# A change to a kernel

A Trainium2 kernel in Tile. Each change is traced through the code before it is run; then its result is given, and at the end why.

## The inputs

The reference program's inputs, by name, type and shape:

~~~text
L0_attn_x: float32 [16, 256, 256]
L0_attn_wq_codes: float32 [256, 2048]
L0_attn_wq_scales: float32 [8, 2048]
L0_attn_bq: float32 [2048]
L0_attn_wk_codes: float32 [256, 2048]
L0_attn_wk_scales: float32 [8, 2048]
L0_attn_bk: float32 [2048]
L0_attn_wv_codes: float32 [256, 2048]
L0_attn_wv_scales: float32 [8, 2048]
L0_attn_bv: float32 [2048]
L0_attn_wo_codes: float32 [2048, 256]
L0_attn_wo_scales: float32 [64, 256]
L0_attn_bo: float32 [256]
L0_ffn_gate_weight: float32 [64, 256]
L0_ffn_Wg: float32 [64, 176, 256]
L0_ffn_Wu: float32 [64, 176, 256]
L0_ffn_Wd: float32 [64, 256, 176]
L0_ffn_Sg: float32 [352, 256]
L0_ffn_Su: float32 [352, 256]
L0_ffn_Sd: float32 [256, 352]
~~~

## The kernel

This version passes the check below. Parts that the changes do not touch are left out, as marked.

~~~python
import math
from contextlib import ExitStack
import concourse.bass as bass
import concourse.tile as tile
from concourse import mybir
from concourse._compat import with_exitstack
from concourse.masks import make_identity, make_upper_triangular
F32 = mybir.dt.float32
F32R = mybir.dt.float32r
I32 = mybir.dt.int32
U32 = mybir.dt.uint32
AF = mybir.ActivationFunctionType
ALU = mybir.AluOpType
AX = mybir.AxisListType
PSUM = bass.MemoryType.PSUM
P = 128
B, S, D = 16, 256, 256
NH, HD = 16, 128
FEAT = NH * HD
T = B * S
NC = T // P
DC = D // P
# ... lines 23 to 25 left out
E, M, CAP, K = 64, 176, 96, 6
NG, TG, GS = 8, 3, 8
MH = M // 2
MS = 352
EPS = 1e-5
SC = 1.0 / math.sqrt(HD)
FLOOR = -87.3
EG = 4
CG = 4
MS_CH = [(0, 128), (128, 128), (256, 96)]
RW = D + 16
# ... lines 37 to 44 stand in the diff
    nc = tc.nc
    x_v = x.rearrange("(c p) d -> p c d", p=P)
    out_v = out.rearrange("(c p) d -> p c d", p=P)
    dram = ctx.enter_context(tc.tile_pool(name="dram", bufs=1, space=bass.MemoryType.DRAM))
    h_d = dram.tile([T, D], F32, name="h_d")
    hT_d = dram.tile([P, NC // CG, DC, CG * P], F32, name="hT_d")
    ovT_d = dram.tile([E, T], F32, name="ovT_d")
    buf_d = dram.tile([E * CAP, RW], F32, name="buf_d")
    y_ds = [dram.tile([T + CAP, D], F32, name=f"y{i}_d") for i in range(NY)]
    keep = ctx.enter_context(tc.tile_pool(name="keep", bufs=1))
    xs = keep.tile([P, NC, D], F32, name="xs")
    lastt = keep.tile([P, E], F32, name="lastt")
    ident = keep.tile([P, P], F32, name="ident")
    eps_t = keep.tile([P, 1], F32, name="eps_t")
    nc.vector.memset(eps_t, EPS)
    make_identity(nc, ident)
    def layer_stats(pool, src, n, tag, out):
        st = pool.tile([P, n, 6], F32, tag=f"{tag}st", name=f"{tag}st")
        mv = pool.tile([P, n, 2], F32, tag=f"{tag}mv", name=f"{tag}mv")
        for c in range(n):
            nc.vector.bn_stats(st[:, c, :], src[:, c, :])
            nc.vector.bn_aggr(mv[:, c, :], st[:, c, :])
            if c == 1 and n > 2:
                yield
        sd = pool.tile([P, n], F32, tag=f"{tag}sd", name=f"{tag}sd")
        rs = pool.tile([P, n], F32, tag=f"{tag}rs", name=f"{tag}rs")
        nc.scalar.activation(sd, mv[:, :, 1], AF.Sqrt, bias=eps_t)
        nc.vector.reciprocal(rs, sd)
        out[:] = mv, rs
        yield
    def attention(split):
        wt = F32R if split else F32
        nm_ = "a" if split else "b"
        ph1, ph0 = ExitStack(), ExitStack()
        rc = ph0.enter_context(tc.tile_pool(name="rc" + nm_, bufs=1, side="right"))
        psm = ph0.enter_context(tc.tile_pool(name="psm" + nm_, bufs=2, side="right", space=PSUM, reuse_waits="tile"))
        rt = None
        wp = ph1.enter_context(tc.tile_pool(name="wp" + nm_, bufs=1))
        cp = ph1.enter_context(tc.tile_pool(name="cp" + nm_, bufs=1))
        at = ph1.enter_context(tc.tile_pool(name="at" + nm_, bufs=2))
        ps = ph1.enter_context(tc.tile_pool(name="ps" + nm_, bufs=2, space=PSUM))
# ... lines 86 to 90 left out
        nc.vector.tensor_scalar(ones, tri0, 0.0, 1.0, ALU.mult, ALU.add)
# ... lines 92 to 94 left out
        nc.gpsimd.iota(base, [[CAP, E]], base=1, channel_multiplier=0, allow_small_or_imprecise_dtypes=True)
        tokid = rc.tile([P, NC], F32, name="tokid")
        nc.gpsimd.iota(tokid, [[P, NC]], base=0, channel_multiplier=1, allow_small_or_imprecise_dtypes=True)
        toki = rc.tile([P, NC], I32, name="toki")
        nc.gpsimd.iota(toki, [[P, NC]], base=0, channel_multiplier=1)
# ... lines 100 to 105 left out
        wk2 = stage.enter_context(tc.tile_pool(name="wk2" + nm_, bufs=2, side="right"))
# ... lines 107 to 110 left out
        from0 = wk2.tile([NR, HPG * P], F32, tag="scale", name="from0", bufs=4)
        nc.vector.tensor_scalar(from0, under, 0.0, None, ALU.is_ge)
        nc.vector.scalar_tensor_tensor(
            sel.rearrange("r k p -> r (k p)"), under, float(QB), from0, ALU.is_lt, ALU.mult
        )
        zero = cp.tile([P, 256], F32, name="zero")
        empty = cp.tile([CAP, RW], F32, name="empty")
        nc.gpsimd.memset(empty[:, D:RW], 0.0)
        nc.gpsimd.iota(empty[:, D : D + 1].bitcast(I32), [[0, 1]], base=T, channel_multiplier=1)
        nc.gpsimd.memset(empty[:, ME : ME + K], -1.0)
        FW = HPG * HD
        views = {
# ... lines 123 to 125 left out
            "wo": (wo.rearrange("(h p) d -> p h d", p=P), so),
        }
        ws, fetched = {}, {}
# ... lines 129 to 133 left out
        def fetch(nm, j):
            codes, scales = piece_of(nm, j)
            a, f = codes.shape[1] // 2, codes.shape[2]
            s = wk2.tile([NR, FW], F32, tag="scale", name=f"s{nm}{j}", bufs=4)[0 : scales.shape[0], 0:f]
            nc.sync.dma_start(s, scales)
            cs = []
            for i in range(2):
                c = wk2.tile([P, a, f], F32, tag="codes", name=f"c{nm}{j}_{i}", bufs=7)
                nc.sync.dma_start(c, codes[:, i * a : (i + 1) * a, :])
                cs.append(c.rearrange("p a f -> p (a f)"))
            fetched[nm, j] = cs, s
        def make_piece(nm, j, on_path):
            n, f = (HPG, D) if nm == "wo" else (DC, FW)
            ws[nm, j] = wp.tile([P, n, f], wt, tag=f"{nm}{j}", name=f"{nm}{j}")
            w = ws[nm, j].rearrange("p a f -> p (a f)")
            cs, s = fetched.pop((nm, j))
            r = s.shape[0]
            if split:
                sr = wk2.tile([NR, FW], F32R, tag="sr", name=f"sr{nm}{j}", bufs=1)[0:r, 0:f]
                nc.scalar.copy(sr, s)
                s = sr
            for i in range(2):
                half = slice(i * FW, (i + 1) * FW)
# ... lines 157 to 217 left out
        def in_stats(c0, n, finish=True):
            for c in range(c0, c0 + n):
                st = at.tile([P, 6], F32, tag="inst", name=f"inst{c}")
# ... lines 221 to 228 left out
        def norm_in(b):
            xn = at.tile([P, 2, D], F32, tag="xn", name=f"xn{b}")
            for c in range(2):
                n = 2 * b + c
                nc.vector.tensor_scalar(
                    xn[:, c, :], xs[:, n, :], in_mv[:, n, 0:1], in_rs[:, n : n + 1], ALU.subtract, ALU.mult
# ... lines 235 to 240 left out
            nc.scalar.copy(xnT[b][0], pt)
            if split:
                nc.vector.tensor_tensor(xnT[b][1], pt, xnT[b][0].bitcast(F32), ALU.subtract)
        vs = {}
        def project_v(b, j, c):
            if c == 0:
                vs[b, j] = at.tile([P, 2, FW], F32, tag="v", name=f"v{b}_{j}", bufs=2)
            pv = psm.tile([P, FW], F32, tag="misc", name=f"pv{b}_{j}_{c}")
            terms = [(x, dc) for dc in range(DC) for x in xnT[b]]
            for i, (x, dc) in enumerate(terms):
                nc.tensor.matmul(
                    pv, lhsT=x[:, dc, c * P : (c + 1) * P], rhs=ws["wv", j][:, dc, :],
                    start=i == 0, stop=i == len(terms) - 1,
                )
            nc.scalar.copy(vs[b, j][:, c, :], pv)
        qks, pexp, pT, oT = {}, {}, {}, {}
        marks = []
        def project_qk(b, h):
            j, o = h // HPG, (h % HPG) * HD
            pq = ps.tile([P, 2, S], F32, tag="qk", name=f"pq{b}_{h}")
            for m, w in enumerate((ws["wq", j], ws["wk", j])):
                terms = [(x, dc) for dc in range(DC) for x in xnT[b]]
                for i, (x, dc) in enumerate(terms):
# ... lines 264 to 267 left out
            qk = at.tile([P, 2, S], F32, tag="qk", name=f"qk{b}_{h}", bufs=3)
            marks[0:] = [nc.vector.tensor_tensor(qk, pq, bqk_t[:, h, :].unsqueeze(2).to_broadcast([P, 2, S]), ALU.add)]
            qks[b, h] = qk
        def scores(b, h):
            qk = qks.pop((b, h))
            sc = ps.tile([P, 2, S], F32, tag="sc", name=f"sc{b}_{h}")
            for c in range(2):
                nc.tensor.matmul(sc[:, c, :], lhsT=qk[:, 0, c * P : (c + 1) * P], rhs=qk[:, 1, :], start=True, stop=True)
            nm = at.tile([P, 2], F32, tag="nm", name=f"nm{b}_{h}")
            nc.vector.tensor_reduce(nm, sc, AX.X, ALU.max, negate=True)
            nms = at.tile([P, 2], F32, tag="nms", name=f"nms{b}_{h}")
            nc.vector.tensor_scalar_mul(nms, nm, SC)
            pe = at.tile([P, 2, S], F32, tag="pe", name=f"pe{b}_{h}", bufs=3)
            ssum = at.tile([P, 2], F32, tag="ssum", name=f"ssum{b}_{h}")
            for c in range(2):
                nc.scalar.activation(
                    pe[:, c, :], sc[:, c, :], AF.Exp, bias=nms[:, c : c + 1], scale=SC, accum_out=ssum[:, c : c + 1]
                )
            rs = at.tile([P, 2], F32, tag="rsum", name=f"rsum{b}_{h}")
            nc.vector.reciprocal(rs, ssum)
            for c in range(2):
                nc.vector.tensor_scalar_mul(pe[:, c, :], pe[:, c, :], rs[:, c : c + 1])
            pexp[b, h] = pe
        def turn(b, h):
            pe = pexp.pop((b, h))
            pt = ps.tile([P, 2, S], F32, tag="pt", name=f"pt{b}_{h}", bufs=1)
# ... lines 294 to 296 left out
            pT[b, h] = at.tile([P, 2, S], F32, tag="pT", name=f"pT{b}_{h}")
            nc.scalar.copy(pT[b, h], pt)
        def weigh(b, h):
            if h == 0:
                oT[b] = parts_of(at, [P, NH, S], "oT", f"oT{b}", 1)
            t = pT.pop((b, h))
            v, o = vs[b, h // HPG], (h % HPG) * HD
            po = ps.tile([P, S], F32, tag="o", name=f"po{b}_{h}", bufs=1)
            for kc in range(2):
                nc.tensor.matmul(po, lhsT=v[:, kc, o : o + HD], rhs=t[:, kc, :], start=kc == 0, stop=kc == 1)
            nc.vector.tensor_scalar_add(oT[b][0][:, h, :], po, bv_t[:, h : h + 1])
            if split:
                nc.vector.scalar_tensor_tensor(
                    oT[b][1][:, h, :], po, bv_t[:, h : h + 1], oT[b][0][:, h, :].bitcast(F32), ALU.add, ALU.subtract
                )
        att = {}
        def project_out(b):
            g = b // 2
            if b % 2 == 0:
                att[g] = rt.tile([P, CG, D], F32, tag="att", name=f"att{g}", bufs=1)
            o = oT.pop(b)
            for c in range(2):
                pp = psm.tile([P, D], F32, tag="misc", name=f"pp{b}_{c}")
                terms = [(x, h) for h in range(NH) for x in o]
                for i, (x, h) in enumerate(terms):
                    nc.tensor.matmul(
                        pp, lhsT=x[:, h, c * P : (c + 1) * P], rhs=ws["wo", h // HPG][:, h % HPG, :],
                        start=i == 0, stop=i == len(terms) - 1,
                    )
                nc.vector.tensor_tensor(att[g][:, (b % 2) * 2 + c, :], pp, bo_t, ALU.add)
        def last_tokens():
# ... lines 328 to 330 left out
            nc.vector.tensor_reduce(lf, pl, AX.X, ALU.max)
            li = rt.tile([E, 1], I32, name="li")
            nc.vector.tensor_copy(li, lf)
            hl = rt.tile([E, D], F32, name="hl")
            nc.gpsimd.indirect_dma_start(
                out=hl, out_offset=None, in_=h_d[:, :],
                in_offset=bass.IndirectOffsetOnAxis(ap=li[:, 0:1], axis=0),
                bounds_check=T - 1, oob_is_err=False,
            )
            hls.append(hl)
        hls = []
        def put_last():
            ins = nc.gpsimd.dma_start(buf_d.rearrange("(e c) d -> e c d", c=CAP)[:, CAP - 1, 0:D], hls[0])
            tc.declare_no_dep(ins.ins, group="scatter" + nm_, reason="the scatters fill no last slot")
            tc.add_to_no_dep_group("scatter" + nm_, ins.ins)
# ... lines 346 to 351 stand in the diff
                    yield range(c, c + 2)
            def tile_of(*shape, dt=F32, tag, bufs=1):
                t = rt.tile([P, CG * shape[0], *shape[1:]], dt, tag=tag, name=f"{tag}{c0}", bufs=bufs)
                return t[:, 0 : n * shape[0]]
# ... lines 356 to 362 stand in the diff
                for c in cs:
                    nc.vector.tensor_scalar(
                        a[:, c, :], a[:, c, :], mv[:, c, 0:1], rs[:, c : c + 1], ALU.subtract, ALU.mult
                    )
                if fine:
                    yield
            x1 = xs[:, c0 : c0 + n, :]
            nc.vector.tensor_add(x1, x1, a)
            yield
# ... lines 372 to 378 stand in the diff
                for c in cs:
                    nc.vector.tensor_scalar(
                        h[:, c, 0:D], x1[:, c, :], mv[:, c, 0:1], rs[:, c : c + 1], ALU.subtract, ALU.mult
                    )
                if fine and cs[0] == 0:
                    yield
            nc.gpsimd.dma_start(h_d.rearrange("(c p) d -> p c d", p=P)[:, c0 : c0 + n, :], h[:, :, 0:D])
            nc.vector.tensor_copy(h[:, :, D].bitcast(I32), toki[:, c0 : c0 + n])
            nc.vector.memset(h[:, :, MW + K : RW], 0.0)
            yield
            hT = rt.tile([P, DC, CG * P], F32, tag="hT", name=f"hT{c0}")[:, :, 0 : n * P]
            for dc in range(DC):
                pt = psm.tile([P, n * P], F32, tag="misc", name=f"hp{c0}_{dc}")
                for c in range(n):
                    nc.tensor.transpose(pt[:, c * P : (c + 1) * P], h[:, c, dc * P : (dc + 1) * P], ident)
                nc.scalar.copy(hT[:, dc, :], pt)
            nc.scalar.dma_start(hT_d[:, g, :, c1 * P : (c1 + n) * P], hT)
            yield
            pl = psm.tile([P, n, E], F32, tag="misc", name=f"pl{c0}")
            for c in range(n):
                for dc in range(DC):
                    nc.tensor.matmul(
                        pl[:, c, :], lhsT=hT[:, dc, c * P : (c + 1) * P], rhs=gate_t[:, dc, :],
                        start=dc == 0, stop=dc == DC - 1,
                    )
            mx = tile_of(1, tag="mx")
            nc.vector.tensor_reduce(mx, pl, AX.X, ALU.max)
            z = tile_of(1, E, tag="z")
# ... lines 407 to 418 stand in the diff
            gv = tile_of(1, 8, tag="gv")
            gi = tile_of(1, 8, dt=U32, tag="gi")
            for cs in halves():
                for c in cs:
                    nc.vector.max(gv[:, c, :], gm[:, c, :])
                    nc.vector.max_index(gi[:, c, :], gv[:, c, :], gm[:, c, :])
                if fine:
                    yield
            gf = tile_of(1, TG, tag="gf")
            nc.vector.tensor_copy(gf, gi[:, :, 0:TG])
            go = tile_of(1, TG, NG, tag="go")
            nc.vector.tensor_tensor(
                go, iota[:, 0:NG].unsqueeze(1).unsqueeze(1).to_broadcast([P, n, TG, NG]),
                gf.unsqueeze(3).to_broadcast([P, n, TG, NG]), ALU.is_equal,
            )
            gk = tile_of(1, NG, tag="gk")
            nc.vector.tensor_reduce(gk, go.rearrange("p c k g -> p c g k"), AX.X, ALU.add)
            gb = tile_of(1, NG, tag="gb")
            nc.vector.tensor_scalar(gb, gk, -FLOOR, FLOOR, ALU.mult, ALU.add)
            if fine:
                yield
            key = tile_of(1, E, tag="key")
            key4 = key.rearrange("p c (g s) -> p (c g) s", s=GS)
            nc.vector.scalar_tensor_tensor(
                key4, z.rearrange("p c (g s) -> p (c g) s", s=GS), FLOOR,
                gk.rearrange("p c g -> p (c g)").unsqueeze(2).to_broadcast([P, n * NG, GS]), ALU.max, ALU.mult,
            )
            nc.vector.tensor_tensor(
                key4, key4, gb.rearrange("p c g -> p (c g)").unsqueeze(2).to_broadcast([P, n * NG, GS]), ALU.add
            )
            yield
            kv = tile_of(1, 8, tag="kv")
            ki = tile_of(1, 8, dt=U32, tag="ki")
            for cs in halves():
                for c in cs:
                    nc.vector.max(kv[:, c, :], key[:, c, :])
# ... lines 455 to 466 stand in the diff
            nc.vector.tensor_tensor(
                oh, iota.unsqueeze(1).to_broadcast([P, n * 2, E]), k2.unsqueeze(2).to_broadcast([P, n * 2, E]), ALU.is_equal
            )
            oh4 = oh.rearrange("p (c k) e -> p c k e", k=2)
            if fine:
                yield
            for c in range(n):
                nc.vector.match_replace(key[:, c, :], kv[:, c, :], key[:, c, :], 1.0)
            if fine:
                yield
            mk = tile_of(1, E, dt=F32R, tag="mk")
# ... lines 478 to 484 stand in the diff
                nc.vector.tensor_add(runs[:, c + 1, :], runs[:, c, :].bitcast(F32), mkf[:, c, :])
                nc.vector.scalar_tensor_tensor(
                    lastt, mkf[:, c, :], tokid[:, c0 + c : c0 + c + 1], lastt, ALU.mult, ALU.max
                )
                if fine and c == 1:
                    yield
            nc.vector.tensor_copy(run, runs[:, n, :].bitcast(F32))
            pp = psm.tile([P, n, E], F32, tag="misc", name=f"pos{c0}")
            nc.tensor.matmul(pp, lhsT=ones, rhs=runs[:, 0:n, :], start=True, stop=False)
            nc.tensor.matmul(pp, lhsT=tri, rhs=mk, start=False, stop=True)
            pos = tile_of(1, E, tag="key")
# ... lines 496 to 501 stand in the diff
            num = tile_of(1, E, tag="z")
            nc.vector.tensor_tensor(num, pos, base.unsqueeze(1).to_broadcast([P, n, E]), ALU.add)
            nc.vector.tensor_tensor(num, num, low, ALU.mult)
            if fine:
                yield
            sv = tile_of(1, 8, tag="sv")
            for c in range(n):
                nc.vector.max(sv[:, c, :], num[:, c, :])
            ov = tile_of(1, 8, tag="ov")
            nc.vector.tensor_scalar(ov, sv, 0.0, far, ALU.is_equal, ALU.mult)
            si = tile_of(1, 8, dt=I32, tag="si", bufs=2)
            nc.vector.scalar_tensor_tensor(si, ov, -1.0, sv, ALU.add, ALU.add)
            for c in range(n):
                for k in range(K):
                    ins = nc.gpsimd.indirect_dma_start(
                        out=buf_d[:, :],
                        out_offset=bass.IndirectOffsetOnAxis(ap=si[:, c, k : k + 1], axis=0),
                        in_=h[:, c, :], in_offset=None,
                        bounds_check=E * CAP - 1, oob_is_err=False,
                    )
                    tc.declare_no_dep(ins.ins, group="scatter" + nm_, reason="no two write one row within the bound")
                    tc.add_to_no_dep_group("scatter" + nm_, ins.ins)
            if final:
                put_last()
            yield
            wov = tile_of(1, E, tag="z")
            nc.vector.tensor_tensor(wov, mkf, low, ALU.subtract)
            nc.vector.tensor_tensor(ez, ez, zr.unsqueeze(2).to_broadcast([P, n, E]), ALU.mult)
            nc.vector.tensor_tensor(wov, wov, ez, ALU.mult)
            pt = psm.tile([E, n * P], F32, tag="misc", name=f"wovp{c0}")
            for c in range(n):
                nc.tensor.transpose(pt[:, c * P : (c + 1) * P], wov[:, c, :], ident)
            yield
            ovT = rt.tile([P, DC, CG * P], F32, tag="hT", name=f"ovT{c0}")[0:E, 0, 0 : n * P]
            nc.scalar.copy(ovT, pt)
            nc.scalar.dma_start(ovT_d[:, c0 * P : (c0 + n) * P], ovT)
        def check_codes(n):
            todo = [(nm, j, i) for nm in views for j in range(NPC) for i in range(2)]
            if chks:
                nc.vector.tensor_tensor(bits, bits, chks.pop(), ALU.bitwise_or)
            if n < len(todo):
                nm, j, i = todo[n]
                codes = piece_of(nm, j)[0]
                a = codes.shape[1] // 2
                t = rt.tile([P, a, codes.shape[2]], F32, tag="chk", name=f"chk{nm}{j}_{i}")
                nc.sync.dma_start(t, codes[:, i * a : (i + 1) * a, :])
                chks.append(t.rearrange("p a f -> p (a f)").bitcast(I32))
        chks = []
        def find_bits():
# ... lines 551 to 553 left out
            nc.vector.tensor_reduce(f2[:, 0:1], bits, AX.X, ALU.max)
            nc.vector.tensor_reduce(f2[:, 1:2], sc_bits.rearrange("p a b -> p (a b)"), AX.X, ALU.max)
            f1 = cp.tile([P, 1], F32, name="f1")
            nc.vector.tensor_reduce(f1, f2, AX.X, ALU.max)
# ... lines 558 to 560 left out
            nc.vector.tensor_reduce(ff, pf, AX.X, ALU.max)
# ... lines 562 to 574 left out
        for i in range(n + 4):
            if i < n:
                b, h = steps[i]
                if later and later[0][0] == i:
                    make_piece(*later.pop(0)[1:], False)
                    if not later:
                        stage.close()
                        rt = ph0.enter_context(
                            tc.tile_pool(name="rt" + nm_, bufs=1, side="right", reuse_waits="tile")
                        )
                if 2 <= i < 8 or 18 <= i < 10 + NC:
                    with tc.issue_after(marks[0].ins):
                        in_stats(i if i < 8 else i - 10, 1, i in (7, 9 + NC))
# ... lines 588 to 598 left out
                project_v(bb, hh // HPG, (i % HPG) // 2)
            if 2 <= i <= n + 1:
                turn(*steps[i - 2])
            if i >= 4 and i % NH == 3:
                bb = i // NH - 1
                project_out(bb)
                if bb == B - 2:
                    routing.append(route(2 * bb, 2))
                elif bb % 2 == 1 and bb < B - 1:
                    routing.append(route(2 * bb - 2, CG))
            if 3 <= i <= n + 2:
# ... lines 610 to 618 stand in the diff
            for _ in r:
                pass
        ph1.close()
        return flag, route(NC - 2, 2), ph0
    def ffn(nm_, last_route, ph0):
        EN = mybir.EngineType
        ph2, ph3, ph4 = ExitStack(), ExitStack(), ExitStack()
        cp = ph2.enter_context(tc.tile_pool(name="cp2" + nm_, bufs=1, reuse_waits="tile"))
        ep = ph2.enter_context(tc.tile_pool(name="ep" + nm_, bufs=2, reuse_waits="tile"))
        ewp = ph3.enter_context(tc.tile_pool(name="ewp" + nm_, bufs=EWB, reuse_waits="tile"))
        ps = ph2.enter_context(tc.tile_pool(name="ps2" + nm_, bufs=2, space=PSUM, reuse_waits="tile"))
        eids = cp.tile([CAP, E], F32, name="eids")
        nc.gpsimd.iota(eids, [[1, E]], base=0, channel_multiplier=0, allow_small_or_imprecise_dtypes=True)
        last = cp.tile([CAP, 1], F32, name="last")
        nc.gpsimd.iota(last, [[0, 1]], base=0, channel_multiplier=1, allow_small_or_imprecise_dtypes=True)
        nc.vector.tensor_scalar(last, last, float(CAP - 1), None, ALU.is_equal)
        ol = cp.tile([E, D], F32, name="ol")
        sg_t = cp.tile([P, DC, MS], F32, name="sg_t")
        nc.sync.dma_start(sg_t, sgT.rearrange("(c p) m -> p c m", p=P))
        su_t = cp.tile([P, DC, MS], F32, name="su_t")
        nc.sync.dma_start(su_t, suT.rearrange("(c p) m -> p c m", p=P))
        sd_t = cp.tile([P, len(MS_CH), D], F32, name="sd_t")
        for i, (m0, m) in enumerate(MS_CH):
            nc.sync.dma_start(sd_t[0:m, i, :], sdT[m0 : m0 + m, :])
        hTs, aTs, gus = {}, {}, {}
# ... lines 644 to 659 stand in the diff
                aTs[g] = ep.tile([P, len(MS_CH), CG * P], F32, tag="aT", name=f"aT{g}")
            pg, pu = gus.pop((g, i))
            sg = ep.tile([P, CG * P], F32, tag="ssg", name=f"ssg{g}_{i}")
            nc.scalar.activation(sg[0:m, :], pg[0:m, :], AF.Silu)
            nc.vector.tensor_mul(aTs[g][0:m, i, :], sg[0:m, :], pu[0:m, :])
        def shared_out(po, g, c, start, stop):
            for i, (m0, m) in enumerate(MS_CH):
                nc.tensor.matmul(
# ... lines 668 to 681 stand in the diff
            w_g = ewp.tile([P, EG, DC, M], F32, tag="wg", name=f"wg{g}")
            nc.sync.dma_start(w_g, wg[:, g * EG : (g + 1) * EG])
            w_u = ewp.tile([P, EG, DC, M], F32, tag="wu", name=f"wu{g}")
            nc.sync.dma_start(w_u, wu[:, g * EG : (g + 1) * EG])
            w_d = ewp.tile([MH, EG, 2, D], F32, tag="wd", name=f"wd{g}")
# ... lines 687 to 712 stand in the diff
                pass
        ph0.close()
        xp = ph4.enter_context(tc.tile_pool(name="xp" + nm_, bufs=2, side="right", reuse_waits="tile"))
# ... lines 716 to 722 stand in the diff
            nc.vector.tensor_tensor(
                eq, bn[:, :, ME : ME + K],
                eids[:, g * EG : (g + 1) * EG].unsqueeze(2).to_broadcast([CAP, EG, K]), ALU.is_equal,
            )
            nc.vector.tensor_tensor(eq, eq, bn[:, :, MW : MW + K], ALU.mult)
            wcs[g] = xp.tile([CAP, EG], F32, tag="wc", name=f"wc{g}")
            nc.vector.tensor_reduce(wcs[g], eq, AX.X, ALU.add)
            nc.vector.tensor_scalar_add(wcs[g], wcs[g], last[:, 0:1])
        def rows_turn(e):
            bn, j = bns[e // EG], e % EG
            pt = pst.tile([P, DC, CAP], F32, tag="t", name=f"bp{e}")
            for dc in range(DC):
                nc.tensor.transpose(pt[:, dc, :], bn[:, j, dc * P : (dc + 1) * P], ident[0:CAP, 0:CAP])
            bTs[e] = xp.tile([P, DC, CAP], F32, tag="bT", name=f"bT{e}", bufs=3)
            nc.vector.tensor_copy(bTs[e], pt)
        def expert_in(e):
            g, j = e // EG, e % EG
            bT = bTs.pop(e)
            pg = ps.tile([CAP, 2, M], F32, tag="a", name=f"pg{e}", bufs=4)
            for m in range(2):
                for dc in range(DC):
                    nc.tensor.matmul(
                        pg[:, m, :], lhsT=bT[:, dc, :], rhs=wts[g][m][:, j, dc, :], start=dc == 0, stop=dc == DC - 1
                    )
            sg = xp.tile([CAP, M], F32, tag="sg", name=f"sg{e}")
            nc.scalar.activation(sg, pg[:, 0, :], AF.Silu)
            return sg, pg
        def expert_mul(e, sg, pg):
            prods[e] = xp.tile([CAP, M], F32, tag="prod", name=f"prod{e}")
            nc.vector.tensor_mul(prods[e], sg, pg[:, 1, :])
        def expert_turn(e):
            a = prods.pop(e)
            pt = pst.tile([MH, 2, CAP], F32, tag="t", name=f"ap{e}")
            for mc in range(2):
                nc.tensor.transpose(pt[:, mc, :], a[:, mc * MH : (mc + 1) * MH], ident[0:CAP, 0:CAP])
            acts[e] = xp.tile([MH, 2, CAP], F32, tag="act", name=f"act{e}")
            nc.vector.tensor_copy(acts[e], pt)
        def expert_out(e):
            g, j = e // EG, e % EG
            if j == 0:
                obs[g] = xp.tile([CAP, EG, D], F32, tag="ob", name=f"ob{g}", bufs=3)
            a = acts.pop(e)
            po = ps.tile([CAP, D], F32, tag="o", name=f"eo{e}")
            for mc in range(2):
# ... lines 767 to 779 stand in the diff
            rows_turn(0)
# ... lines 781 to 922 stand in the diff
    more = nc.values_load(flag[0:1, 0:1], min_val=0, max_val=1)
    with tc.If(more != 0):
        _, r, ph0 = attention(False)
        ffn("b", r, ph0)
def kernel(**inputs):
    import numpy as np
    import concourse.bacc as bacc
    from concourse.bass_utils import run_bass_kernel_spmd
    a = {k: np.asarray(v) for k, v in inputs.items()}
    A, F = "L0_attn_", "L0_ffn_"
    def experts_in(w):
        return w.reshape(E, M, DC, P).transpose(3, 0, 2, 1)
    arrays = {
        "x": a[A + "x"].reshape(T, D),
# ... lines 937 to 939 left out
        "wo": a[A + "wo_codes"], "so": a[A + "wo_scales"],
# ... lines 941 to 946 left out
        "wd": a[F + "Wd"].reshape(E, D, 2, MH).transpose(3, 0, 2, 1),
# ... lines 948 to 951 left out
    args = [
        nc.dram_tensor(k, v.shape, mybir.dt.from_np(v.dtype), kind="ExternalInput").ap() for k, v in arrays.items()
    ]
    args.append(nc.dram_tensor("out", (T, D), F32, kind="ExternalOutput").ap())
# ... lines 956 to 958 left out
    return r.results[0]["out"].reshape(B, S, D)
~~~

## The check

Each version is built for the chip and then run in the instruction-level simulator with its race detector on. The run must end, and the outputs must be finite and agree with the reference within bounds. A version can fail by a data race, a semaphore race, a deadlock, NaN or inf, wrong values, a read of memory that it has not written, or a refusal by the build. The simulator fills memory that was never written with NaN and refuses most reads of bytes that still belong to an earlier tile. Tile gives a tile its slot at its first write; tiles of one tag take their slots in the order in which the code first writes them, while other ready work may be reordered; a deadlock over slots is found when the kernel is built. The race detector takes semaphore waits and drains, with what follows from them, as order. Queue order serves between TensorE's matmuls and transposes, except in the row-tile case below; on another engine it does not order a compute instruction's write after an earlier compute instruction's read, whatever the distance. It also counts as data races, when nothing orders them, two engines on one PSUM bank and 32-partition quadrant, reads included; two matmuls from different row tiles of one tiling mode into one bank and quadrant; and two Pool instructions in which different Q7 cores both read or both write the same 16 partitions, the cores being counted from each operand's start partition. A wait on an engine's compute instruction covers its earlier compute instructions. Most reads of SBUF or PSUM bytes last written under another tensor's name are refused, padding included.

## Change 1, to the kernel above

~~~diff
--- before.py
+++ after.py
@@ -37,8 +37,10 @@
 ME, MW = D + 1, D + 1 + K
 EWB = 5
 NY = 3
+EY = 44
 SG0 = NC // CG // 2
 LOW = 0xFFF
+BARRIER = (2, 2, 0, 1, 2, 2, 2, 1)
 MANT = 0x7FFFFF
 @with_exitstack
 def block_kernel(ctx, tc, x, wq, sq, wk, sk, wv, sv, wo, so, bqk, bv, bo, gateT, wg, wu, wd, sgT, suT, sdT, out):
@@ -346,6 +348,7 @@
         def route(c0, n):
             g, c1 = c0 // CG, c0 % CG
             final = c0 + n == NC
+            mid = c0 + n <= NC - CG
             fine = c0 + n <= NC - 2 * CG
             def halves():
                 for c in range(0, n, 2):
@@ -356,7 +359,7 @@
             a = att[g][:, c1 : c1 + n, :]
             out = []
             for _ in layer_stats(rt, a, n, "n2", out):
-                if fine:
+                if mid:
                     yield
             mv, rs = out
             for cs in halves():
@@ -372,7 +375,7 @@
             h = tile_of(1, RW, tag="h", bufs=2)
             out = []
             for _ in layer_stats(rt, x1, n, "n3", out):
-                if fine:
+                if mid:
                     yield
             mv, rs = out
             for cs in halves():
@@ -407,12 +410,6 @@
             nc.vector.tensor_tensor(z, pl, mx.unsqueeze(2).to_broadcast([P, n, E]), ALU.subtract)
             ez = tile_of(1, E, tag="ez")
             nc.scalar.activation(ez, z, AF.Exp)
-            if fine:
-                yield
-            zs = tile_of(1, tag="zs")
-            nc.vector.tensor_reduce(zs, ez, AX.X, ALU.add)
-            zr = tile_of(1, tag="zr")
-            nc.vector.reciprocal(zr, zs)
             yield
             gm = tile_of(1, NG, tag="gm")
             nc.vector.tensor_reduce(gm, z.rearrange("p c (g s) -> p c g s", s=GS), AX.X, ALU.max)
@@ -455,12 +452,6 @@
                     nc.vector.max_index(ki[:, c, :], kv[:, c, :], key[:, c, :])
                 if fine:
                     yield
-            ek = tile_of(1, 8, tag="ek")
-            nc.scalar.activation(ek, kv, AF.Exp)
-            nc.vector.tensor_tensor(
-                h[:, :, MW : MW + K], ek[:, :, 0:K], zr.unsqueeze(2).to_broadcast([P, n, K]), ALU.mult
-            )
-            nc.vector.tensor_copy(h[:, :, ME : ME + K], ki[:, :, 0:K])
             k2 = tile_of(2, tag="k2")
             nc.vector.tensor_copy(k2.rearrange("p (c k) -> p c k", k=2), ki[:, :, K:8])
             oh = tile_of(2, E, tag="oh")
@@ -478,7 +469,8 @@
             mkf = mk.bitcast(F32)
             nc.vector.scalar_tensor_tensor(mk, key, 0.5, oh4[:, :, 0, :], ALU.is_ge, ALU.subtract)
             nc.vector.tensor_tensor(mk, mkf, oh4[:, :, 1, :], ALU.subtract)
-            yield
+            if not final:
+                yield
             runs = rt.tile([P, CG + 1, E], F32R, tag="runs", name=f"runs{c0}")
             nc.vector.tensor_copy(runs[:, 0, :], run)
             for c in range(n):
@@ -496,6 +488,16 @@
             nc.scalar.copy(pos, pp)
             if final:
                 last_tokens()
+            ek = tile_of(1, 8, tag="ek")
+            nc.scalar.activation(ek, kv, AF.Exp)
+            zs = tile_of(1, tag="zs")
+            nc.vector.tensor_reduce(zs, ez, AX.X, ALU.add)
+            zr = tile_of(1, tag="zr")
+            nc.vector.reciprocal(zr, zs)
+            nc.vector.tensor_tensor(
+                h[:, :, MW : MW + K], ek[:, :, 0:K], zr.unsqueeze(2).to_broadcast([P, n, K]), ALU.mult
+            )
+            nc.vector.tensor_copy(h[:, :, ME : ME + K], ki[:, :, 0:K])
             yield
             low = tile_of(1, E, tag="low")
             nc.vector.scalar_tensor_tensor(low, pos, float(CAP - 1), mkf, ALU.is_lt, ALU.mult)
@@ -610,9 +612,9 @@
                 weigh(*steps[i - 3])
             if routing and next(routing[0], 0) == 0:
                 routing.pop(0)
-            if split and i >= 64 and i % 4 == 0:
-                check_codes((i - 64) // 4)
-            if split and i == 208:
+            if split and i >= 88 and i % 4 == 0:
+                check_codes((i - 88) // 4)
+            if split and i == 232:
                 with tc.issue_after(marks[0].ins):
                     flag = find_bits()
         for r in routing:
@@ -644,16 +646,16 @@
         def load_h(g):
             hTs[g] = ep.tile([P, DC, CG * P], F32, tag="hT", name=f"hs{g}")
             nc.scalar.dma_start(hTs[g], hT_d[:, g])
-        def shared_in(g, i):
+        def shared_in(g, i, ws=(0, 1)):
             m0, m = MS_CH[i]
-            gus[g, i] = []
-            for w in (sg_t, su_t):
+            for w in ws:
+                w = (sg_t, su_t)[w]
                 pg = ps.tile([P, CG * P], F32, tag="a", name=f"sp{g}_{i}", bufs=4)
                 for dc in range(DC):
                     nc.tensor.matmul(
                         pg[0:m, :], lhsT=w[:, dc, m0 : m0 + m], rhs=hTs[g][:, dc, :], start=dc == 0, stop=dc == DC - 1
                     )
-                gus[g, i].append(pg)
+                gus.setdefault((g, i), []).append(pg)
         def shared_act(g, i):
             m = MS_CH[i][1]
             if i == 0:
@@ -668,14 +670,17 @@
                     po, lhsT=aTs[g][0:m, i, c * P : (c + 1) * P], rhs=sd_t[0:m, i, :],
                     start=start and i == 0, stop=stop and i == len(MS_CH) - 1,
                 )
-        def shared_put(g):
-            s = ep.tile([P, CG, D], F32, tag="ssg2", name=f"s{g}", bufs=1)
-            for c in range(0, CG, 2):
-                po = ps.tile([P, 2, D], F32, tag="o", name=f"so{g}_{c}")
-                for i in range(2):
-                    shared_out(po[:, i, :], g, c + i, True, True)
-                nc.scalar.copy(s[:, c : c + 2, :], po)
-            nc.scalar.dma_start(y_ds[0][g * CG * P : (g + 1) * CG * P].rearrange("(c p) d -> p c d", p=P), s)
+        ss = {}
+        def shared_put(g, c):
+            if c == 0:
+                ss[g] = ep.tile([P, CG, D], F32, tag="ssg2", name=f"s{g}", bufs=1)
+            s = ss[g]
+            po = ps.tile([P, 2, D], F32, tag="o", name=f"so{g}_{c}")
+            for i in range(2):
+                shared_out(po[:, i, :], g, c + i, True, True)
+            nc.scalar.copy(s[:, c : c + 2, :], po)
+            if c and g < SG0:
+                nc.scalar.dma_start(y_ds[0][g * CG * P : (g + 1) * CG * P].rearrange("(c p) d -> p c d", p=P), s)
         NG_ = E // EG
         wts, bns, bTs, wcs, prods, acts, obs = {}, {}, {}, {}, {}, {}, {}
         def load_group(g):
@@ -687,26 +692,36 @@
             nc.sync.dma_start(w_d, wd[:, g * EG : (g + 1) * EG])
             wts[g] = (w_g, w_u, w_d)
         def shared_steps():
-            units = [(g, i) for g in range(SG0) for i in range(len(MS_CH))]
-            for n, (g, i) in enumerate(units):
-                shared_in(g, i)
-                yield
-                if n >= 1:
-                    shared_act(*units[n - 1])
-                if i == 0 and 1 <= g < SG0 - 1:
-                    load_h(g + 1)
-                if i == 1 and g >= 1:
+            late = []
+            for g in range(SG0):
+                for i in range(len(MS_CH)):
+                    shared_in(g, i, (0,))
                     yield
-                    shared_put(g - 1)
-            shared_act(*units[-1])
-            shared_put(SG0 - 1)
+                    shared_in(g, i, (1,))
+                    for f in late:
+                        f()
+                    late = [lambda g=g, i=i: shared_act(g, i)]
+                    if i == 0 and 1 <= g < SG0 - 1:
+                        load_h(g + 1)
+                    yield
+                    if i == 1 and g >= 1:
+                        for c in range(0, CG, 2):
+                            shared_put(g - 1, c)
+                            yield
+            shared_act(SG0 - 1, len(MS_CH) - 1)
+            yield
+            for c in range(0, CG, 2):
+                shared_put(SG0 - 1, c)
         with tc.manual_schedule(engines={EN.PE, EN.DVE, EN.Activation, EN.SP}):
             load_h(0)
             load_h(1)
             for g in range(EWB):
                 load_group(g)
             sh = shared_steps()
-            next(sh)
+            for fill in BARRIER:
+                for _ in range(fill):
+                    next(sh)
+                next(last_route, None)
             for _ in last_route:
                 next(sh, None)
             for _ in sh:
@@ -716,7 +731,8 @@
         pst = ph4.enter_context(tc.tile_pool(name="pst" + nm_, bufs=2, side="right", space=PSUM, reuse_waits="tile"))
         def load_buf(g):
             bns[g] = xp.tile([CAP, EG, RW], F32, tag="bn", name=f"bn{g}", bufs=5)
-            nc.gpsimd.dma_start(bns[g], buf_d.rearrange("(g j c) d -> g c j d", j=EG, c=CAP)[g])
+            q = nc.gpsimd if g < 4 else nc.sync
+            q.dma_start(bns[g], buf_d.rearrange("(g j c) d -> g c j d", j=EG, c=CAP)[g])
         def slot_weights(g):
             bn = bns[g]
             eq = xp.tile([CAP, EG, K], F32, tag="eq", name=f"eq{g}")
@@ -767,13 +783,21 @@
                 nc.tensor.matmul(po, lhsT=a[:, mc, :], rhs=wts[g][2][:, j, mc, :], start=mc == 0, stop=mc == 1)
             nc.scalar.mul(obs[g][:, j, :], po, wcs[g][:, j : j + 1])
             nc.gpsimd.indirect_dma_start(
-                out=y_ds[e % NY][:, :],
+                out=y_ds[e % (NY if e < EY else 2)][:, :],
                 out_offset=bass.IndirectOffsetOnAxis(ap=bns[g][:, j, D : D + 1].bitcast(I32), axis=0),
                 in_=obs[g][:, j, :], in_offset=None,
                 bounds_check=T + CAP - 1, oob_is_err=True, compute_op=ALU.add,
             )
             if j == EG - 1:
                 nc.scalar.dma_start(ol[g * EG : (g + 1) * EG, :], obs[g][CAP - 1 : CAP, :, :])
+        G = SG0 + 1
+        ends = [0, G, 1, G + 1, 2, G + 2, 3, SG0]
+        pieces = {0: (G + 1, 1), 1: (G + 1, 2), 2: (G + 2, 0), 3: (G + 2, 1), 4: (G + 2, 2)}
+        y2s = {}
+        def load_y2(g):
+            t = xp.tile([P, EG * RW], F32, tag="bn", name=f"y2_{g}", bufs=5)
+            y2s[g] = t[:, 0 : CG * D].rearrange("p (c d) -> p c d", d=D)
+            nc.sync.dma_start(y2s[g], y_ds[2][g * CG * P : (g + 1) * CG * P].rearrange("(c p) d -> p c d", p=P))
         with tc.manual_schedule():
             for g in range(4):
                 load_buf(g)
@@ -781,142 +805,126 @@
             rows_turn(1)
             slot_weights(0)
             load_h(SG0)
-            load_h(SG0 + 1)
+            load_h(G)
             for e in range(E + 2):
                 g, j = e // EG, e % EG
                 if e + 2 < E:
                     rows_turn(e + 2)
                 if e < E:
                     sg, pg = expert_in(e)
+                else:
+                    shared_in(G, e - E)
+                if e in (24, 32, 40):
+                    shared_in(SG0, (e - 24) // 8)
                 if 1 <= e <= E:
                     expert_turn(e - 1)
                 if e < E:
                     expert_mul(e, sg, pg)
+                else:
+                    if e > E:
+                        shared_act(G, 0)
+                if e in (25, 33, 41):
+                    shared_act(SG0, (e - 25) // 8)
+                    if e == 41:
+                        load_h(G + 1)
+                if e in (46, 54):
+                    shared_put(SG0, (e - 46) // 4)
                 if j == 2 and g + 1 < NG_:
                     slot_weights(g + 1)
                 if e >= 2:
                     expert_out(e - 2)
-                if j == 3 and g >= 1 and g + 3 < NG_:
-                    load_buf(g + 3)
-                if j == 1 and g >= 1 and g + EWB - 1 < NG_:
-                    load_group(g + EWB - 1)
-                if e >= E:
-                    shared_in(SG0, e - E)
-                    if e > E:
-                        shared_act(SG0, 0)
-            ph4.close()
+                if j == 1 and g >= 1:
+                    if g + 3 < NG_:
+                        load_buf(g + 3)
+                    if g + EWB - 1 < NG_:
+                        load_group(g + EWB - 1)
+                    if g + 3 > NG_ and g < NG_:
+                        load_y2(ends[g + 2 - NG_])
             ph3.close()
-            yp = ph2.enter_context(tc.tile_pool(name="yp" + nm_, bufs=6, reuse_waits="tile"))
-            loaded, ysum, stat = {}, {}, {}
+            yp = ph2.enter_context(tc.tile_pool(name="yp" + nm_, bufs=8, reuse_waits="tile"))
+            loaded, stat = {}, {}
             def load_y(g):
                 r = slice(g * CG * P, (g + 1) * CG * P)
-                ys = [yp.tile([P, CG, D], F32, tag=f"y{i}", name=f"y{i}_{g}") for i in range(NY)]
-                for i in range(NY):
+                ys = [yp.tile([P, CG, D], F32, tag=f"y{i}", name=f"y{i}_{g}") for i in range(2)]
+                for i in range(2):
                     nc.sync.dma_start(ys[i], y_ds[i][r].rearrange("(c p) d -> p c d", p=P))
                 ovT = yp.tile([E, CG * P], F32, tag="ovT", name=f"ovT{g}")
                 nc.sync.dma_start(ovT, ovT_d[:, r])
+                if g not in y2s:
+                    load_y2(g)
                 loaded[g] = ovT, ys
-            def sum_y(g):
+            def sum_y(g, parts):
                 ys = loaded[g][1]
-                ysum[g] = yp.tile([P, CG, D], F32, tag="y", name=f"y{g}")
-                nc.gpsimd.tensor_add(ysum[g], ys[0], ys[1])
-                return lambda: nc.vector.tensor_add(ysum[g], ysum[g], ys[2])
+                for c, n in parts:
+                    r = slice(c, c + n)
+                    nc.gpsimd.tensor_add(ys[0][:, r, :], ys[0][:, r, :], ys[1][:, r, :])
+                    nc.vector.tensor_add(ys[0][:, r, :], ys[0][:, r, :], y2s[g][:, r, :])
+                    if g == SG0:
+                        nc.vector.tensor_add(ys[0][:, r, :], ys[0][:, r, :], ss[g][:, r, :])
             def put_out(g, c):
-                ovT, y = loaded[g][0], ysum[g]
+                ovT, y = loaded[g][0], loaded[g][1][0]
                 po = ps.tile([P, 2, D], F32, tag="o", name=f"ov{g}_{c}")
                 for i in range(2):
-                    if g >= SG0:
+                    if g > SG0:
                         shared_out(po[:, i, :], g, c + i, True, False)
                     nc.tensor.matmul(
-                        po[:, i, :], lhsT=ovT[:, (c + i) * P : (c + i + 1) * P], rhs=ol, start=g < SG0, stop=True
+                        po[:, i, :], lhsT=ovT[:, (c + i) * P : (c + i + 1) * P], rhs=ol, start=g <= SG0, stop=True
                     )
                 return lambda: nc.vector.tensor_tensor(y[:, c : c + 2, :], y[:, c : c + 2, :], po, ALU.add)
-            def take_stats(chunks, tag):
-                n = len(chunks)
-                st = yp.tile([P, n, 6], F32, tag=f"st{tag}", name=f"st{tag}_{chunks[0]}", bufs=2)
-                mv = yp.tile([P, n, 2], F32, tag=f"mv{tag}", name=f"mv{tag}_{chunks[0]}", bufs=2)
-                for i, (g, c) in enumerate(chunks):
-                    nc.vector.bn_stats(st[:, i, :], ysum[g][:, c, :])
+            def take_stats(g, c0, n):
+                st = yp.tile([P, n, 6], F32, tag=f"st{n}", name=f"st{g}_{c0}", bufs=2)
+                mv = yp.tile([P, n, 2], F32, tag=f"mv{n}", name=f"mv{g}_{c0}", bufs=2)
+                for i in range(n):
+                    nc.vector.bn_stats(st[:, i, :], loaded[g][1][0][:, c0 + i, :])
                     nc.vector.bn_aggr(mv[:, i, :], st[:, i, :])
-                return chunks, mv
-            def factors(parts, tag):
-                for i, (chunks, mv) in enumerate(parts):
-                    n = len(chunks)
-                    rs = yp.tile([P, n], F32, tag=f"rs{tag}{i}", name=f"rs{tag}{i}_{chunks[0]}", bufs=2)
-                    nc.scalar.activation(rs, mv[:, :, 1], AF.Sqrt, bias=eps_t)
-                    stat[chunks[0]] = rs
-                for i, (chunks, mv) in enumerate(parts):
-                    n = len(chunks)
-                    rs = stat.pop(chunks[0])
-                    nc.vector.reciprocal(rs, rs)
-                    nb = yp.tile([P, n], F32, tag=f"nb{tag}{i}", name=f"nb{tag}{i}_{chunks[0]}", bufs=2)
-                    nc.vector.scalar_tensor_tensor(nb, mv[:, :, 0], -1.0, rs, ALU.mult, ALU.mult)
-                    for j, c in enumerate(chunks):
-                        stat[c] = rs[:, j : j + 1], nb[:, j : j + 1]
-            def norm_out(g, c, n, eng):
-                y = ysum[g][:, c : c + n, :]
+                rs = yp.tile([P, n], F32, tag=f"rs{n}", name=f"rs{g}_{c0}", bufs=2)
+                nc.scalar.activation(rs, mv[:, :, 1], AF.Sqrt, bias=eps_t)
+                stat[g, c0] = rs, mv
+            def norm_out(g, c0, n, eng):
+                y = loaded[g][1][0][:, c0 : c0 + n, :]
+                rs, mv = stat.pop((g, c0))
+                nc.vector.reciprocal(rs, rs)
+                nb = yp.tile([P, n], F32, tag=f"nb{n}", name=f"nb{g}_{c0}", bufs=2)
+                nc.vector.scalar_tensor_tensor(nb, mv[:, :, 0], -1.0, rs, ALU.mult, ALU.mult)
                 for i in range(n):
-                    rs, nb = stat.pop((g, c + i))
-                    nc.scalar.activation(y[:, i, :], y[:, i, :], AF.Identity, bias=nb, scale=rs)
-                eng.tensor_add(y, y, xs[:, g * CG + c : g * CG + c + n, :])
-                nc.sync.dma_start(out_v[:, g * CG + c : g * CG + c + n, :], y)
-            for k in range(3):
-                load_y(k)
-                load_y(SG0 + k)
-            shared_in(SG0, 2)
-            shared_act(SG0, 1)
-            shared_in(SG0 + 1, 0)
-            shared_act(SG0, 2)
-            load_h(SG0 + 2)
-            shared_act(SG0 + 1, 0)
-            for f in (sum_y(0), sum_y(SG0)):
-                f()
-            for k in range(SG0):
-                g, l, last = SG0 + k, k, k == SG0 - 1
-                nx = g + 1 if g + 1 < NC // CG else None
-                nn = g + 2 if g + 2 < NC // CG else None
-                sums = [] if last else [sum_y(l + 1), sum_y(g + 1)]
-                add = [put_out(l, 0), put_out(l, 2)]
-                if nx:
-                    shared_in(nx, 1)
+                    nc.scalar.activation(y[:, i, :], y[:, i, :], AF.Identity, bias=nb[:, i : i + 1], scale=rs[:, i : i + 1])
+                eng.tensor_add(y, y, xs[:, g * CG + c0 : g * CG + c0 + n, :])
+                nc.sync.dma_start(out_v[:, g * CG + c0 : g * CG + c0 + n, :], y)
+            whole, halves = [(0, CG)], [(0, 2), (2, 2)]
+            for g in ends[0:5]:
+                load_y(g)
+            shared_in(G, 2)
+            shared_act(G, 1)
+            load_h(G + 2)
+            shared_in(G + 1, 0)
+            shared_act(G, 2)
+            sum_y(ends[0], whole)
+            for n, g in enumerate(ends):
+                last = n == len(ends) - 1
+                nx = ends[n + 1] if not last else None
+                add = [put_out(g, 0), put_out(g, 2)]
+                if n == 0:
+                    shared_act(G + 1, 0)
+                if n in pieces:
+                    shared_in(*pieces[n])
+                if last:
+                    add[0]()
+                    take_stats(g, 0, 2)
+                    norm_out(g, 0, 2, nc.gpsimd)
+                    add[1]()
+                    take_stats(g, 2, 2)
+                    norm_out(g, 2, 2, nc.vector)
+                    continue
                 for f in add:
                     f()
-                parts = [take_stats([(l, c) for c in range(CG)], "l")]
-                if nx:
-                    shared_act(nx, 1)
-                if last:
-                    factors(parts, "l")
-                    parts = []
-                    norm_out(l, 0, CG, nc.gpsimd)
-                add = put_out(g, 0)
-                if nx:
-                    shared_in(nx, 2)
-                add()
-                if last:
-                    factors([take_stats([(g, 0), (g, 1)], "g")], "g")
-                    norm_out(g, 0, 2, nc.gpsimd)
-                if nx:
-                    shared_act(nx, 2)
-                put_out(g, 2)()
-                if last:
-                    factors([take_stats([(g, 2), (g, 3)], "g")], "g")
-                    norm_out(g, 2, 2, nc.vector)
-                    continue
-                if nn:
-                    shared_in(nn, 0)
-                parts.append(take_stats([(g, c) for c in range(CG)], "g"))
-                if nn:
-                    shared_act(nn, 0)
-                    if nn + 1 < NC // CG:
-                        load_h(nn + 1)
-                factors(parts, "m")
-                for f in sums:
-                    f()
-                if k + 3 < SG0:
-                    load_y(l + 3)
-                    load_y(g + 3)
-                norm_out(l, 0, CG, nc.gpsimd)
+                if n - 1 in pieces:
+                    shared_act(*pieces[n - 1])
+                take_stats(g, 0, CG)
+                if n + 5 < len(ends):
+                    load_y(ends[n + 5])
+                sum_y(nx, halves if n + 2 == len(ends) else whole)
                 norm_out(g, 0, CG, nc.gpsimd)
+            ph4.close()
             ph2.close()
     flag, r, ph0 = attention(True)
     ffn("a", r, ph0)
~~~

### Trace

1. The diff, in order.
 - Constants: `EY = 44`, `BARRIER` (eight fill counts summing to 12).
 - `route`: `mid` gates the `layer_stats` yields. `zs`, `zr`, `ek` and the `h` weight and id writes move behind `pos`. One yield is dropped when final.
 - `check_codes` and `find_bits` shift by 24 steps.
 - `shared_in` takes `ws`, and fills `gus` with `setdefault`.
 - `shared_put(g, c)` handles half a group, keeps `ss[g]`, and stores only for `g < SG0`.
 - `shared_steps` becomes finer, and its driver is rewritten.
 - `load_buf` goes to `nc.sync` from g = 4.
 - Scatters use `e % 2` for e >= 44.
 - New: `ends`, `pieces`, `load_y2` (tag "bn").
 - The expert loop now does group 4's shared work.
 - The tail is rewritten: `yp` bufs 8, no `y` or `y2` tags, `ph4` closed at the end.

2. Does `route` read anything before it is written? `ez` is written by `nc.scalar.activation(ez, z, AF.Exp)`, read by the moved `zs`, and rewritten only later by `ez*zr`. `kv` and `ki` are written before `ek`. The columns of `h` are written before the indirect scatter that reads `h[:, c, :]`. Columns D and MW+K.. are still written earlier. Closed by code order with Tile's dependencies.

3. `check_codes`: the old first index was (64-64)//4 = 0, with the flag at 208. The new first is (88-88)//4 = 0, with the flag at 232. Both have 36 steps before the flag, and the loop runs to n + 4. With B*NH = 256 steps, 232 is inside. Same count, closed.

4. `shared_steps`: does it exhaust tag "a" (4 bufs) or end early? Trip (0,0): one bank, yield, second bank, no late act, yield. Trip (0,1): banks three and four, then `shared_act(0,0)` frees the first two. Trip (0,2) takes those. At most four are live. Yields: 4*6 + 3*2 + 1 = 31, and BARRIER calls `next(sh)` 12 times, so no StopIteration. `shared_put(g-1, c)` at i = 1 follows `shared_act(g-1,2)`, run as `late` in (g,0). `load_h(g+1)` in (g,0) reuses hs{g-1}, whose last matmul was in (g-1,2). Closed.

5. Expert loop, tag "a". At e = 24: pg24 plus two for (4,0); at e = 25: pg25 makes four, then `expert_mul` and `shared_act(4,0)` free them. At e = 64 (5,0) takes two, at e = 65 (5,1) two more, then act (5,0). No cycle. `shared_put(SG0, (e-46)//4)` gives c = 0 at 46 and c = 2 at 54, after act (4,2) at 41. `ss[4]` stays in "ssg2" (bufs 1), last allocated; closed.

6. hT and y2. `load_h(6)` at e = 41 reuses hs4 after `shared_in(4,2)` at 40. `load_h(7)` reuses hs5 after `shared_in(G,2)`. `load_y2(0)` at g = 14 (e = 57) takes the slot of bn11, whose last scatter (e 47) was emitted at 49. y2_5 at e = 61 takes bn12's, last used at 53. `y_ds[2]` gets its last scatter from e = 41 (41 % 3 = 2), since e >= 44 uses 0 and 1; so the data are complete and emitted earlier. y2_7, at n = 0, takes y2_0's slot, read by `sum_y(ends[0])` before the loop. Closed.

7. Space: `ph4` stays open beside `yp`. `yp` has y0, y1 (4 KiB each) and ovT (2 KiB): 10 KiB * 8 = 80 KiB. It follows `ewp`, which held (5632*2 + 8192)*5 = 97,280 bytes while `xp` was also open. Small stat tags add little. PSUM: a 4, o 2, t 2 = 8 banks, as during the experts. Fits.

8. Tail: is each aT slab written before `put_out` reads it? `ends` = [0, 5, 1, 6, 2, 7, 3, 4]. `put_out(g, c)` runs `shared_out` at once when `g > SG0`, and only the final add is deferred in the lambda. So groups 5, 6, 7 are read at n = 1, 3, 5.
 - Group 5: act (5,0) at e = 65, (5,1) and (5,2) before the loop. Read at n = 1, complete.
 - Group 6: act (6,0) at n = 0. `shared_in(6,1)` at n = 0, act at n = 1; `shared_in(6,2)` at n = 1, act at n = 2. Read at n = 3, complete.
 - Group 7: `pieces[2]` = (7,0), act at n = 3; `pieces[3]` = (7,1), act at n = 4; `pieces[4]` = (7,2), `shared_in` at n = 4, act at n = 5.

9. Within n = 5: does the act come before the read? The body runs `add = [put_out(g, 0), put_out(g, 2)]` first. `if n - 1 in pieces: shared_act(*pieces[n - 1])` stands after `for f in add: f()`. So both `put_out(7, ·)` calls emit matmuls with `lhsT=aTs[7][0:96, 2, ...]` before `nc.vector.tensor_mul(aTs[7][0:m, 2, :], ...)` is emitted. The block is `tc.manual_schedule()`, and a dependency can only make the later write wait on the earlier read, never the reverse.

10. What do those bytes hold? "aT" has 2 bufs: aT4, aT5, aT6, aT7, so aT7 takes aT5's slot at act (7,0), n = 3, after `put_out(5)` at n = 1. Slabs 0 and 1 are rewritten under aT7's name; slab 2 was last written as aT5. The matmul therefore reads bytes that belong to an earlier tile, which the check refuses. Were it allowed, group 7's output would be wrong instead.

11. Remaining: on GpSimd `sum_y` and `norm_out` touch SBUF only, so the Trainium skill's bar on GpSimd reading PSUM is respected; the PSUM add is on Vector with one PSUM input. `ends[7]` = 4 uses `start=g <= SG0` with no `shared_out`, and adds `ss[4]` in `sum_y`. Consistent.

12. Ranking: the slab read in step 9 is certain on every schedule, since it is an order of emission. Nothing found earlier stops the build. The forecast is a refused read of another tile's data at n = 5.

Verdict before the run: it reads memory that it has not written, or goes out of bounds (chance of passing: 4 in 100).

### Result

The version read memory that it had not written, or went out of bounds.

~~~text
RuntimeError: Attempt to read data for sbuf tensor aT7_17020 (id: 2954) accessed memory that's potentially conflicting with
  - aT5_16763 (line 662, id: 2903)
~~~

## Trying a fix

Steps 9 and 10 found this fault: the matmuls of `aT7` met slab 2 still owned by `aT5`, allocated at line 662. A repair must emit `shared_act(7, 2)` before `put_out(7, 0)`. Moving the act to the loop head does so for every piece and keeps `pieces`.

~~~diff
--- before.py
+++ after.py
@@ -903,4 +903,6 @@
                 last = n == len(ends) - 1
                 nx = ends[n + 1] if not last else None
+                if n - 1 in pieces:
+                    shared_act(*pieces[n - 1])
                 add = [put_out(g, 0), put_out(g, 2)]
                 if n == 0:
@@ -918,6 +920,4 @@
                 for f in add:
                     f()
-                if n - 1 in pieces:
-                    shared_act(*pieces[n - 1])
                 take_stats(g, 0, CG)
                 if n + 5 < len(ends):
~~~

All three slabs of `aT7` are now written before `put_out(7, 0)`. `aT7` is first written at n = 3, after the last reads of `aT5` at n = 1, so its slot is free. Each act now precedes the next `shared_in`, so tag "a" holds two banks at a time instead of four, and no tile is added. The remaining risk is a fault in the long tail or in space that the early stop hid. Chance of passing: 85 in 100.

The patched version passed the check.

The run confirms that with the acts at the loop head the check passes; the patched version was not run on a chip. The patch cures the fault. It gives up the place of the other four acts behind the deferred adds, though only (7,2) needed moving. Listing (7,2) a trip earlier in `pieces` is not open as the table stands, since key 3 already holds (7,1) and each key holds one unit; moving the act of (7,2) alone ahead of `put_out(7, 0)` would give the needed order (not run). The forecast's "two banks at a time" holds inside the loop only: before it, `shared_in(G, 2)` precedes `shared_act(G, 1)`, which makes four.

## Why change 1 failed

The check's rule decides: most reads of bytes that still belong to an earlier tile are refused, this matmul's among them, and Tile's waits keep the emitted order of a read and a later write. In the kernel before the change, `shared_act(nx, 2)` ran one trip before `put_out` read group nx.

On a chip the emitted order would feed group 5's third slab into group 7's output, so harm follows from the code (not run).

The trace in hindsight. The forecast before the first run was right. Steps 8 to 10 decided it: the schedule of `pieces`, the read ahead of the act at n = 5, and the slot inherited from aT5.

Step 5 is false in "pg25 makes four": `expert_mul(24)` already reads pg24 at e = 24, so at e = 25 pg25 and the two banks of (4,0) make three live. The conclusion of no cycle there still holds.

Step 3's "256 steps" rests on left-out lines, since the definitions of `steps` and `n` are not printed. The patched version keeps the space and the y2 slots as the change set them, and it was built and passed with both.

To carry over. When a software-pipelined tail is rescheduled through a table, run the last unit of the last group by hand: its producing act must be emitted before the matmuls that read that slab, especially where the tile's slot still holds an earlier group.
